# A change to a kernel

A Trainium2 kernel in raw Bass. Each change is traced through the code before it is run; then its result is given, and at the end why.

## The inputs

From the reference program:

~~~python
kernel_name = 'mk_xattn_ffn_d1_seqx_r2_a4f768'
~~~

The reference program's inputs, by name, type and shape:

~~~text
x: float32 [2, 2048, 512]
ctx_1024: float32 [2, 77, 512]
mask_SxS2_bk1: bool [2048, 77]
L0_xattn_q_w: float32 [512, 512]
L0_xattn_q_b: float32 [512]
L0_xattn_k_w: float32 [512, 512]
L0_xattn_k_b: float32 [512]
L0_xattn_v_w: float32 [512, 512]
L0_xattn_v_b: float32 [512]
L0_xattn_o_w: float32 [512, 512]
L0_xattn_o_b: float32 [512]
L0_ffn_gate_w: float32 [8, 512]
L0_ffn_gate_up_proj: float32 [8, 512, 1024]
L0_ffn_down_proj: float32 [8, 512, 512]
~~~

## The kernel

This version passes the check below. Parts that the changes do not touch are left out, as marked.

~~~python
from contextlib import ExitStack
import concourse.bass as bass
from concourse import mybir
P = 128
F32 = mybir.dt.float32
F32R = mybir.dt.float32r
BF16 = mybir.dt.bfloat16
I32 = mybir.dt.int32
U32 = mybir.dt.uint32
U8 = mybir.dt.uint8
ALU = mybir.AluOpType
ACT = mybir.ActivationFunctionType
AX = mybir.AxisListType
B, S, D = 2, 2048, 512
KEYS, HEADS, HD = 77, 16, 32
KP = KEYS + 1
E, FF = 8, 512
LN_EPS, TOPK_EPS = 1e-5, 1e-9
C = D // P
HG = P // HD
J = HEADS // HG
GK = HG * KP
M = 3
MK = GK // M
VC = P + HG
TILES = B * S // P
GT = 4
GROUPS = TILES // GT
ROW = D + 1 + E
MINT = 3
REG = B * S + MINT * P
NOBODY = 8191
WCH = 6
MAXT = 2 * TILES + MINT * E
SCALE = 1.0 / float(HD) ** 0.5
MASKED = -1e30
assert GK % M == 0 and GK % 2 == 0
def build(nc, x, ctxT, mask, wq, q_b, wk, k_b, wv, v_b, wo, o_b, gw, gu, dn, out):
    with ExitStack() as ctx:
        def sb(name, shape, dt=F32):
            return ctx.enter_context(nc.sbuf_tensor(name, shape, dt))
        def sem(name):
            return ctx.enter_context(nc.semaphore(name))
        slots = nc.dram_tensor("slots", [E * REG, ROW], F32, kind="Internal").ap()
        xr_rows = x.rearrange("b s d -> (b s) d")
        out_rows = out.rearrange("b s d -> (b s) d")
        WE = C * (2 * FF) + C * D
        ops = sb("ops", [P, 4 * WE], F32R)
        CD = C * GT * P
        def part(at, inner):
            v = ops[:, at:at + 2 * CD].rearrange("p (h c n) -> p h c n", h=2, c=C)
            assert v.shape[3] == inner
            return v
# ... lines 54 to 71 left out
        SMW = HEADS * KP
# ... lines 73 to 75 left out
        h2T = stage[:, c_at + 2 * D:c_at + 3 * D]
        wraw = stage[:, :].rearrange("p (w n) -> p w n", w=WCH)
        xres = sb("xres", [P, 2, D])
        x2 = sb("x2", [P, 2, D])
        rows = sb("rows", [P, 2, GT, ROW])
# ... lines 81 to 83 left out
        ident = sb("ident", [P, P])
        tri = sb("tri", [P, P], BF16)
        ones = sb("ones", [P, P], BF16)
        ones1 = sb("ones1", [1, P])
        gw_s = sb("gw_s", [P, C, E])
        qb_s = sb("qb_s", [P, J])
        kb_s = sb("kb_s", [P, J])
        vb_s = x2[0:1, 1, :]
        ob_s = sb("ob_s", [P, D])
        hsel = sb("hsel", [P, M, HG])
        toki = sb("toki", [P, TILES], U32)
        iota8i = sb("iota8i", [P, E], I32)
        iota8 = sb("iota8", [P, E])
# ... lines 97 to 105 left out
        lg = sb("lg", [P, 2, GT, E])
        top = sb("top", [P, GT, E])
        topi = sb("topi", [P, GT, E], U32)
        topf = sb("topf", [P, GT, 2])
        hot = sb("hot", [P, 2, GT, E])
        picked = sb("picked", [P, GT + 1, E], BF16)
        dif = sb("dif", [P, GT, E])
        ex = sb("ex", [P, GT, E])
        zs = sb("zs", [P, GT, 1])
        rz = sb("rz", [P, GT, 1])
        pp = sb("pp", [P, GT, 2])
        count = sb("count", [P, E])
        slot = sb("slot", [P, GT, E])
        tmp = sb("tmp", [P, GT, E])
        slotf = sb("slotf", [P, 2, GT])
        sloti = sb("sloti", [P, 2, 2, GT], U32)
        ntok = sb("ntok", [P, E], I32)
# ... lines 123 to 133 left out
        bT, bQ, bS0, bS1, bP0, bP1, bV, bO = (
            ctx.enter_context(nc.psum_tensor(n, [P, 512], F32))
            for n in ("bT", "bQ", "bS0", "bS1", "bP0", "bP1", "bV", "bO"))
        bS, bP = [bS0, bS1], [bP0, bP1]
        names = """ld_wq ld_wo ld_wk ld_wv ld_ctx ld_mask ld_small mraw_set ctx_pad consts const_tiles
        cr_done wq_hi wq_lo wo_hi wo_lo kp kp_out kz k_hi k_lo vp v_tmp v_hi v_lo v_ones mask_done tok_done
        ln1 rs1d nm1d xn tx xh xl qp qh ql sp ma mxd sub ex_done pt ph pl pv rc cn tc ch cl op
        xb x2d ln2 rs2d nm2d hn th h2 rt lgd route dif_d exr hot_d rank
        counts pads zrow cchain
        rw whi wlo gt sgd th2 hh hl up hm tx2 rxh rxl dnp gat accd sct mshift m0""".split()
        s = {n: sem(n) for n in names}
# ... lines 145 to 147 left out
        scat = [sem(f"scat{i}") for i in range(GT)]
        w_in = [sem(f"w_in{i}") for i in range(WCH)]
        def rows_of(g, i):
            return (i // 2) * S + (2 * g + i % 2) * P
        block = ctx.enter_context(nc.Block())
        def has(t):
            return 0 <= t < TILES
        ROUTE_STEPS = 27
        STEPS = range(-9, TILES + 8)
        @block.sync
        def _(sp):
            sp.dma_start(stage[:, 0:4 * D].rearrange("p (c n) -> p c n", c=C),
# ... lines 160 to 166 left out
            def load_x(t):
                g, i = t // GT, t % GT
                if t >= 4:
                    sp.wait_ge(s["tx"], t - 3)
                elif i == 0:
                    sp.wait_ge(s["wq_hi"], 1)
                    sp.wait_ge(s["wq_lo"], 1)
                sp.dma_start(xin[:, i, :], xr_rows[bass.ds(rows_of(g, i), P), :]).then_inc(x_in[i], 16)
# ... lines 175 to 190 left out
            def load_w(e, ch):
                n = e * WCH + ch
                if n >= WCH:
                    sp.wait_ge(s["wlo"], n - WCH + 1)
                if ch < 4:
                    src = gu[e, ch * P:(ch + 1) * P, :]
                    sp.dma_start(wraw[:, ch, :], src).then_inc(w_in[ch], 16)
                else:
                    src = dn[e].rearrange("(c p) n -> p c n", p=P)[:, 2 * (ch - 4):2 * (ch - 4) + 2, :]
                    sp.dma_start(wraw[:, ch, :].rearrange("p (c n) -> p c n", c=2), src).then_inc(w_in[ch], 16)
# ... lines 201 to 214 left out
            def load_rows(e, k, t):
                if not isinstance(t, int) or t > 0:
                    sp.wait_ge(s["tx2"], t)
                    sp.wait_ge(s["m0"], t)
                sp.dma_start(rowb, slots[bass.ds(k * P + e * REG, P), :]).then_inc(s["rw"], 16)
# ... lines 220 to 232 left out
        def _(pool):
# ... lines 234 to 257 left out
            g_.iota(firsti[:, :], pattern=[[REG, E]], base=0, channel_multiplier=0).then_inc(s["tok_done"], 1)
            g_.memset(picked[:, GT, :], 0.0).then_inc(s["const_tiles"], 1)
            def rstd(t, ve, rs, mv, nm, from_, rsd, nmd, per):
                i = t % 4
                pool.wait_ge(s[from_], per * t + per)
                g_.tensor_tensor(rs[:, i, :], ve[:, i, :], mhalf[:, :], ALU.pow).then_inc(s[rsd], 1)
                pool.wait_ge(s[rsd], t + 1)
                g_.tensor_scalar(nm[:, i, :], mv[:, i, 0:1], rs[:, i, 0:1], -1.0, ALU.mult, ALU.mult).then_inc(s[nmd], 1)
            for st in STEPS:
                if has(st - 3):
                    rstd(st - 3, ve2, rs2, mv2, nm2, "ln2", "rs2d", "nm2d", 3)
                if has(st - 1):
                    t = st - 1
                    if t == 0:
                        pool.wait_ge(s["ld_small"], 16 * 5)
                    pool.wait_ge(xr_in[t % 2], 16 * (t // 2 + 1))
                    g_.tensor_tensor(xres[:, t % 2, :], xres[:, t % 2, :], ob_s[:, :], ALU.add).then_inc(s["xb"], 1)
                if has(st + 9):
                    if st + 9 == 0:
# ... lines 277 to 280 left out
                    v = smx[:, st % 2, :].rearrange("p (h n) -> p h n", h=HEADS)
                    g_.tensor_tensor(v, v, mxs[:, st % 2, :, None].broadcast_to([P, HEADS, KP]),
                                     ALU.subtract).then_inc(s["sub"], 1)
                if has(st - 8):
                    g2, i = (st - 8) // GT, (st - 8) % GT
                    if i == 0:
                        pool.wait_ge(s["route"], ROUTE_STEPS * (g2 + 1))
                    if g2:
                        pool.wait_ge(scat[i], 16 * 2 * g2)
                    for k in range(2):
                        pool.indirect_dma_start(
                            out=slots[:, :], out_offset=bass.IndirectOffsetOnAxis(ap=sloti[:, g2 % 2, k, i:i + 1], axis=0),
                            in_=rows[:, g2 % 2, i, :], in_offset=None).then_inc(scat[i], 16)
            for q in x_st:
                pool.wait_ge(q, 16 * TILES // 2)
            g_.memset(padrow[:, :], 0.0).then_inc(s["zrow"], 1)
            pool.wait_ge(s["zrow"], 1)
            g_.memset(padrow[:, D:D + 1].bitcast(U32), NOBODY).then_inc(s["zrow"], 1)
            g_.memset(got, 0.0).then_inc(s["zrow"], 1)
            pool.wait_ge(s["zrow"], 3)
            def combine(t):
                pool.indirect_dma_start(
                    out=got, out_offset=None, in_=out_rows[:, :],
                    in_offset=bass.IndirectOffsetOnAxis(ap=meta[2][:, 0:1], axis=0),
                    bounds_check=B * S - 1, oob_is_err=False).then_inc(s["gat"], 16)
                pool.wait_ge(s["accd"], t + 1)
                g_.tensor_tensor(idle[:, :], zero[:, 0:1], zero[:, 0:1], ALU.add)
                pool.indirect_dma_start(
                    out=out_rows[:, :], out_offset=bass.IndirectOffsetOnAxis(ap=meta[2][:, 0:1], axis=0),
                    in_=acc, in_offset=None,
                    bounds_check=B * S - 1, oob_is_err=False).then_inc(s["sct"], 16)
                pool.wait_ge(s["sct"], 16 * t + 16)
            def move(to, of):
                return g_.tensor_tensor(meta[to][:, :], meta[of][:, :], zero[:, :], ALU.add)
            def shift(t):
                pool.wait_ge(s["m0"], t + 2)
                move(2, 1).then_inc(s["mshift"], 1)
                pool.wait_ge(s["mshift"], 2 * t + 1)
                move(1, 0).then_inc(s["mshift"], 1)
# ... lines 320 to 333 left out
        def _(act):
            a = nc.scalar
            def copy(o, i):
                return a.activation(o, i, ACT.Copy)
            cx = rflat[:, 4 * D:4 * D + C * B * KP].rearrange("p (c b n) -> p c b n", c=C, b=B)
            def ph(t, j):
                n = 4 * t + j
                act.wait_ge(s["pt"], n + 1)
                if n >= 2:
                    act.wait_ge(s["pv"], n - 1)
                copy(pT[0:MK, j % 2, 0, :], bP[j % 2][0:MK, 0:M * P]).then_inc(s["ph"], 1)
# ... lines 345 to 372 left out
            def norm(t, dst, src, rs, nm):
                i = t % 4
                return a.activation(dst, src, ACT.Identity, scale=rs[:, i, 0:1], bias=nm[:, i, 0:1])
            for st in STEPS:
# ... lines 377 to 414 left out
                if has(st - 3):
                    act.wait_ge(s["th"], st - 2)
                    if st - 3 >= 1:
                        act.wait_ge(s["rt"], st - 3)
                    copy(h2T, bT[:, :]).then_inc(s["h2"], 1)
                if has(st + 9):
                    t = st + 9
                    act.wait_ge(s["nm1d"], t + 1)
                    norm(t, xin[:, t % 4, :], xin[:, t % 4, :], rs1, nm1).then_inc(s["xn"], 1)
                gr = (st - 6) // GT
                if (st - 6) % GT == 0 and 0 <= gr < GROUPS:
                    act.wait_ge(s["dif_d"], gr + 1)
                    a.activation(ex[:, :, :], dif[:, :, :], ACT.Exp).then_inc(s["exr"], 1)
            def split_hi(e, ch):
                n = e * WCH + ch
                act.wait_ge(w_in[ch], 16 * (e + 1))
                w = e % 2
                dst = (w_gu[w][0][:, ch, :] if ch < 4 else
                       w_dn[w][0][:, 2 * (ch - 4):2 * (ch - 4) + 2, :].rearrange("p c n -> p (c n)"))
                copy(dst, wraw[:, ch, :]).then_inc(s["whi"], 1)
            act.wait_ge(s["qp"], 4 * GROUPS)
            for ch in range(WCH):
                split_hi(0, ch)
            act.wait_ge(s["op"], TILES)
            act.wait_ge(s["counts"], 1)
            def silu(t):
                act.wait_ge(s["gt"], t + 1)
                if not isinstance(t, int) or t > 0:
                    act.wait_ge(s["hm"], t)
                a.activation(sg, bS0[:, :], ACT.Silu).then_inc(s["sgd"], 1)
            def hidden_hi(p):
                act.wait_ge(s["th2"], p + 1)
                if not isinstance(p, int) or p > 0:
                    act.wait_ge(s["dnp"], p)
                copy(hT[:, 0, :], bT[:, :]).then_inc(s["hh"], 1)
            def rows_hi(t):
                act.wait_ge(s["tx2"], t + 1)
                if not isinstance(t, int) or t > 0:
                    act.wait_ge(s["up"], t)
                copy(rT[:, 0, :], bQ[:, :]).then_inc(s["rxh"], 1)
            rows_hi(0)
            for e in range(E):
                cnt = act.value_load(ntile[0:1, e:e + 1], min_val=MINT, max_val=B * S // P)
                before = act.value_load(tbase[0:1, e:e + 1], min_val=0, max_val=MAXT) if e else -1
                for k in range(2):
                    p = before + k
                    silu(p + 1)
                    if e or k:
                        hidden_hi(p)
                    rows_hi(p + 2)
                    if e + 1 < E:
                        if k == 0 and e:
                            act.wait_ge(s["dnp"], p + 1)
                        for ch in range(3 * k, 3 * k + 3):
                            split_hi(e + 1, ch)
                with act.Fori(1, cnt - 1) as k:
                    p = before + 1 + k
                    silu(p + 1)
# ... lines 473 to 477 left out
        def _(dve):
            v = nc.vector
            def f(ap):
                return ap.bitcast(F32)
            def lo(dst, full, hi):
                return v.tensor_tensor(dst, full, f(hi), ALU.subtract)
# ... lines 484 to 498 left out
            def ln(t, src, stt, mv, ve, name):
                i = t % 4
                v.bn_stats(stt[:, i, :], src).then_inc(s[name], 1)
                dve.wait_ge(s[name], 3 * t + 1)
                v.bn_aggr(mv[:, i, :], stt[:, i, :]).then_inc(s[name], 1)
                dve.wait_ge(s[name], 3 * t + 2)
                v.tensor_scalar(ve[:, i, :], mv[:, i, 1:2], LN_EPS, None, ALU.add).then_inc(s[name], 1)
            def ln_x(t):
                dve.wait_ge(x_in[t % 4], 16 * (t // 4 + 1))
                ln(t, xin[:, t % 4, :], st1, mv1, ve1, "ln1")
# ... lines 509 to 540 left out
            def pl(t, j):
                dve.wait_ge(s["ph"], 4 * t + j + 1)
                lo(pT[0:MK, j % 2, 1, :], bP[j % 2][0:MK, 0:M * P], pT[0:MK, j % 2, 0, :]).then_inc(s["pl"], 1)
            def mask_add(t, j):
                dve.wait_ge(s["sp"], 4 * t + j + 1)
                if t >= 2 and j == 0:
                    dve.wait_ge(s["pt"], 4 * (t - 1))
                if t == 0 and j == 0:
                    dve.wait_ge(s["wo_lo"], 1)
                    dve.wait_ge(s["kp"], J)
                g, i = t // GT, t % GT
                mt = 2 * g + i % 2
                v.tensor_tensor(smx[:, t % 2, j * GK:(j + 1) * GK].rearrange("p (h n) -> p h n", h=HG),
                                bS[j % 2][:, 0:GK].rearrange("p (h n) -> p h n", h=HG),
                                mbias[:, bass.ds(mt, 1), :].broadcast_to([P, HG, KP]), ALU.add).then_inc(s["ma"], 1)
            def context(t, h):
                dve.wait_ge(s["pv"], 4 * t + 2 * h + 2)
                pvv = bV[:, 0:2 * VC].rearrange("p (j n) -> p j n", j=2)
                v.reciprocal(rden[:, h], pvv[:, :, P:VC]).then_inc(s["rc"], 1)
                dve.wait_ge(s["rc"], 2 * t + h + 1)
                if t >= 2 and h == 0:
                    dve.wait_ge(s["tc"], t - 1)
                v.tensor_tensor(ctok[:, t % 2, h * 256:(h + 1) * 256].rearrange("p (j h n) -> p j h n", j=2, h=HG),
                                pvv[:, :, 0:P].rearrange("p j (h n) -> p j h n", h=HG),
                                rden[:, h, :, :, None].broadcast_to([P, 2, HG, HD]), ALU.mult).then_inc(s["cn"], 1)
            def route_1(g):
                n = [ROUTE_STEPS * g]
                def link(ins):
                    n[0] += 1
                    ins.then_inc(s["route"], 1)
                    dve.wait_ge(s["route"], n[0])
                for i in range(GT):
                    r = v.max(top[:, i, :], lg[:, g % 2, i, :])
                    if i == GT - 1:
                        link(r)
                    else:
                        r.then_inc(s["route"], 1)
                        n[0] += 1
                for i in range(GT):
                    r = v.max_index(topi[:, i, :], top[:, i, :], lg[:, g % 2, i, :])
                    if i == GT - 1:
                        link(r)
                    else:
                        r.then_inc(s["route"], 1)
                        n[0] += 1
                v.tensor_tensor(dif[:, :, :], top[:, :, :], top[:, :, 0:1].broadcast_to([P, GT, E]),
                                ALU.subtract).then_inc(s["dif_d"], 1)
                link(v.tensor_copy(topf[:, :, :], topi[:, :, 0:2]))
                for k in range(2):
                    r = v.tensor_tensor(hot[:, k], iota8[:, None, :].broadcast_to([P, GT, E]),
                                        topf[:, :, k:k + 1].broadcast_to([P, GT, E]), ALU.is_equal)
                link(r)
                v.tensor_tensor(picked[:, 0:GT, :], hot[:, 0], hot[:, 1], ALU.add).then_inc(s["hot_d"], 1)
                return n[0]
            def route_2(g, at):
                n = [at]
                def link(ins):
                    n[0] += 1
                    ins.then_inc(s["route"], 1)
                    dve.wait_ge(s["route"], n[0])
                q = g % 2
                dve.wait_ge(s["exr"], g + 1)
                link(v.tensor_reduce(zs[:, :, 0], ex[:, :, :], AX.X, ALU.add))
                link(v.reciprocal(rz[:, :, 0], zs[:, :, 0]))
                link(v.tensor_tensor(pp[:, :, :], ex[:, :, 0:2], rz[:, :, :].broadcast_to([P, GT, 2]), ALU.mult))
                for _ in range(2):
                    link(v.scalar_tensor_tensor(zs[:, :, 0], pp[:, :, 0], TOPK_EPS, pp[:, :, 1], ALU.add, ALU.add))
                    link(v.reciprocal(rz[:, :, 0], zs[:, :, 0]))
                    link(v.tensor_tensor(pp[:, :, :], pp[:, :, :], rz[:, :, :].broadcast_to([P, GT, 2]), ALU.mult))
                link(v.tensor_tensor(tmp[:, :, :], hot[:, 0], pp[:, :, 0:1].broadcast_to([P, GT, E]), ALU.mult))
                link(v.tensor_tensor(slot[:, :, :], hot[:, 1], pp[:, :, 1:2].broadcast_to([P, GT, E]), ALU.mult))
                v.tensor_tensor(rows[:, q, :, D + 1:ROW], tmp[:, :, :], slot[:, :, :], ALU.add)
                link(v.tensor_copy(rows[:, q, :, D].bitcast(U32), toki[:, bass.ds(g * GT, GT)]))
                dve.wait_ge(s["rank"], g + 1)
                v.tensor_tensor(slot[:, :, :], bT[:, 0:GT * E].rearrange("p (t e) -> p t e", t=GT),
                                count[:, None, :].broadcast_to([P, GT, E]), ALU.add).then_inc(s["hot_d"], 1)
                dve.wait_ge(s["hot_d"], 3 * g + 2)
                v.tensor_tensor(count[:, :], count[:, :], bT[:, GT * E:GT * E + E], ALU.add).then_inc(s["hot_d"], 1)
                for k in range(2):
                    link(v.tensor_tensor(tmp[:, :, :], slot[:, :, :], hot[:, k], ALU.mult))
                    link(v.tensor_reduce(slotf[:, k, :], tmp[:, :, :], AX.X, ALU.add))
                v.tensor_copy(sloti[:, q, :, :], slotf[:, :, :]).then_inc(s["route"], 1)
                assert n[0] + 1 == ROUTE_STEPS * (g + 1)
            at = 0
            for st in STEPS:
                g, i = st // GT, st % GT
                if has(st):
# ... lines 628 to 649 left out
                if 0 <= gq < GROUPS:
                    dve.wait_ge(s["qh"], 4 * gq + i + 1)
                    v.scalar_tensor_tensor(qT[gq % 2][:, 1, i, :], bQ[:, :], qb_s[:, i:i + 1], f(qT[gq % 2][:, 0, i, :]),
                                           ALU.add, ALU.subtract).then_inc(s["ql"], 1)
                if has(st - 2):
                    dve.wait_ge(s["ch"], st - 1)
                    lo(cT[:, 1, :], bT[:, :], cT[:, 0, :]).then_inc(s["cl"], 1)
                if has(st - 1):
                    context(st - 1, 0)
                    pl(st - 1, 2)
                    pl(st - 1, 3)
                if has(st - 2):
                    t = st - 2
                    dve.wait_ge(s["op"], t + 1)
                    dve.wait_ge(s["xb"], t + 1)
                    if t >= 2:
                        dve.wait_ge(x_st[t % 2], 16 * (t // 2))
                        dve.wait_ge(s["hn"], t - 1)
                    v.tensor_tensor(x2[:, t % 2, :], bO[:, :], xres[:, t % 2, :], ALU.add).then_inc(s["x2d"], 1)
                    dve.wait_ge(s["x2d"], t + 1)
                    ln(t, x2[:, t % 2, :], st2, mv2, ve2, "ln2")
                if has(st - 1):
                    context(st - 1, 1)
                if has(st - 3):
                    t = st - 3
                    dve.wait_ge(s["rt"], t + 1)
                    v.tensor_copy(lg[:, (t // GT) % 2, t % GT, :], bT[:, 0:E]).then_inc(s["lgd"], 1)
                    dve.wait_ge(s["lgd"], t + 1)
                gr = (st - 6) // GT
                if (st - 6) % GT == 0 and 0 <= gr < GROUPS:
                    at = route_1(gr)
                gr = (st - 7) // GT
                if (st - 7) % GT == 0 and 0 <= gr < GROUPS:
                    route_2(gr, at)
            dve.wait_ge(s["hot_d"], 3 * GROUPS)
            v.tensor_tensor(ntok[:, :], count[:, :], first[:, :], ALU.subtract).then_inc(s["cchain"], 1)
            dve.wait_ge(s["cchain"], 1)
            v.tensor_scalar(ntile[:, :], ntok[:, :], float(P - 1), None, ALU.add).then_inc(s["cchain"], 1)
            dve.wait_ge(s["cchain"], 2)
            v.tensor_scalar(ntile[:, :], ntile[:, :], 7, None, ALU.logical_shift_right).then_inc(s["cchain"], 1)
            dve.wait_ge(s["cchain"], 3)
            v.tensor_scalar(ntile[:, :], ntile[:, :], float(MINT), None, ALU.max).then_inc(s["cchain"], 1)
            v.memset(tbase[:, 0:1], -1).then_inc(s["cchain"], 1)
            for e in range(E):
# ... lines 694 to 697 left out
            def split_lo(e, ch):
                n = e * WCH + ch
                dve.wait_ge(s["whi"], n + 1)
                w = e % 2
                def at_(h):
                    return (w_gu[w][h][:, ch, :] if ch < 4 else
                            w_dn[w][h][:, 2 * (ch - 4):2 * (ch - 4) + 2, :].rearrange("p c n -> p (c n)"))
                lo(at_(1), wraw[:, ch, :], at_(0)).then_inc(s["wlo"], 1)
            for ch in range(WCH):
                split_lo(0, ch)
            def rows_lo(p):
                dve.wait_ge(s["rxh"], p + 3)
                lo(rT[:, 1, :], bQ[:, :], rT[:, 0, :]).then_inc(s["rxl"], 1)
                if not isinstance(p, int) or p > -1:
                    dve.wait_ge(s["mshift"], 2 * p + 2)
                elif p == -1:
                    dve.wait_ge(s["zrow"], 5)
                v.tensor_copy(meta[0][:, :], rowb[:, D:ROW].bitcast(U32)).then_inc(s["m0"], 1)
            def hidden_lo(p):
                dve.wait_ge(s["hh"], p + 1)
                lo(hT[:, 1, :], bT[:, :], hT[:, 0, :]).then_inc(s["hl"], 1)
            def hidden(t):
                dve.wait_ge(s["sgd"], t + 1)
                dve.wait_ge(s["up"], t + 1)
                dve.wait_ge(s["th2"], t) if not isinstance(t, int) or t > 0 else None
                v.tensor_tensor(hid, bS1[:, :], sg, ALU.mult).then_inc(s["hm"], 1)
            def accumulate(e, p):
                dve.wait_ge(s["dnp"], p + 1)
                dve.wait_ge(s["gat"], 16 * p + 16)
                v.scalar_tensor_tensor(acc, bO[:, :], meta[2][:, 1 + e:2 + e].bitcast(F32), got, ALU.mult, ALU.add).then_inc(s["accd"], 1)
            rows_lo(-2)
            for e in range(E):
                cnt = dve.value_load(ntile[0:1, e:e + 1], min_val=MINT, max_val=B * S // P)
                before = dve.value_load(tbase[0:1, e:e + 1], min_val=0, max_val=MAXT) if e else -1
                for k in range(2):
                    p = before + k
                    if e or k:
                        hidden_lo(p)
                    hidden(p + 1)
                    rows_lo(p)
                    if e or k:
                        accumulate(e if k else e - 1, p)
                    if e + 1 < E:
                        for ch in range(3 * k, 3 * k + 3):
                            split_lo(e + 1, ch)
                with dve.Fori(1, cnt - 1) as k:
                    p = before + 1 + k
                    hidden_lo(p)
# ... lines 746 to 752 left out
        def _(pe):
            te = nc.tensor
            def three(o, ws, xs, n):
                for c in range(n):
                    for at, (a, b) in enumerate(((0, 0), (0, 1), (1, 0))):
                        r = te.matmul(o, ws(a, c), xs(b, c), start=(c == 0 and at == 0),
                                      stop=(c == n - 1 and at == 2))
                return r
            def transposes(bank, src):
                for c in range(C):
                    r = te.transpose(bank[:, c * P:(c + 1) * P], src[:, c * P:(c + 1) * P], ident[:, :])
                return r
# ... lines 765 to 792 left out
            def scores(t, j):
                g, b = t // GT, (t % GT) // 2
                if t % GT == 0 and j == 0:
                    pe.wait_ge(s["ql"], 4 * (g + 1))
                if t == 0 and j == 0:
                    pe.wait_ge(s["k_lo"], J * HG)
                n = 4 * t + j
                if n >= 2:
                    pe.wait_ge(s["ma"], n - 1)
                cs = slice((t % GT) * P, (t % GT + 1) * P)
                q = qT[g % 2]
                three(bS[j % 2][:, 0:GK], lambda h, c: q[:, h, j, cs], lambda h, c: kbd[:, h, b, j, :], 1).then_inc(s["sp"], 1)
            def probs_T(t, j):
                n = 4 * t + j
                if j == 0:
                    pe.wait_ge(s["ex_done"], t + 1)
                if n >= 2:
                    pe.wait_ge(s["pl"], n - 1)
                for m in range(M):
                    at = j * GK + m * MK
                    r = te.transpose(bP[j % 2][0:MK, m * P:(m + 1) * P], smx[:, t % 2, at:at + MK], ident[:, :])
                r.then_inc(s["pt"], 1)
            def values(t, j):
                b = (t % GT) // 2
                pe.wait_ge(s["pl"], 4 * t + j + 1)
                if j % 2 == 0 and (t or j):
                    pe.wait_ge(s["cn"], 2 * t + j // 2)
                if t == 0 and j == 0:
                    pe.wait_ge(s["v_lo"], B * M)
                three(bV[:, (j % 2) * VC:(j % 2 + 1) * VC],
                      lambda h, m: pT[0:MK, j % 2, h, m * P:(m + 1) * P],
                      lambda h, m: vbd[0:MK, h, b, j, m, :], M).then_inc(s["pv"], 1)
            for st in STEPS:
# ... lines 826 to 831 left out
                if has(st + 8):
                    t = st + 8
                    if t == 0:
                        pe.wait_ge(s["const_tiles"], 7)
                    pe.wait_ge(s["xn"], t + 1)
                    if st - 4 >= 0:
                        pe.wait_ge(s["lgd"], st - 3)
                    if (st - 8) % GT == 0 and st - 8 >= 0:
                        pe.wait_ge(s["hot_d"], 3 * ((st - 8) // GT + 1))
                    if t >= 1:
                        pe.wait_ge(s["xl"], t)
                    transposes(bT, xin[:, t % 4, :]).then_inc(s["tx"], 1)
                if has(st):
                    scores(st, 2)
# ... lines 846 to 859 left out
                if has(st - 2):
                    t = st - 2
                    pe.wait_ge(s["cn"], 2 * t + 2)
                    pe.wait_ge(s["xl"], min(TILES, st + 9))
                    if not has(st + 8):
                        pe.wait_ge(s["lgd"], st - 3) if st - 3 > 0 else None
                        if (st - 8) % GT == 0 and st - 8 >= 0:
                            pe.wait_ge(s["hot_d"], 3 * ((st - 8) // GT + 1))
                    transposes(bT, ctok[:, t % 2, :]).then_inc(s["tc"], 1)
                if has(st - 1):
                    values(st - 1, 0)
# ... lines 871 to 873 left out
                if has(st - 3):
                    t = st - 3
                    pe.wait_ge(s["hn"], t + 1)
                    pe.wait_ge(s["cl"], min(TILES, st - 1))
                    if t >= 1:
                        pe.wait_ge(s["lgd"], t)
                    transposes(bT, rows[:, (t // GT) % 2, t % GT, 0:D]).then_inc(s["th"], 1)
                if has(st - 2):
                    t = st - 2
                    pe.wait_ge(s["cl"], t + 1)
                    if t >= 1:
                        pe.wait_ge(s["x2d"], t)
                    if t == 0:
                        pe.wait_ge(s["wo_lo"], 1)
                    three(bO[:, :], lambda h, c: cT[:, h, c * P:(c + 1) * P], lambda h, c: wo_s[:, h, c, :], C).then_inc(s["op"], 1)
                if has(st - 1):
                    values(st - 1, 2)
                    values(st - 1, 3)
                if has(st - 3):
                    t = st - 3
                    pe.wait_ge(s["h2"], t + 1)
                    for c in range(C):
                        r = te.matmul(bT[:, 0:E], h2T[:, c * P:(c + 1) * P], gw_s[:, c, :], start=(c == 0), stop=(c == C - 1))
                    r.then_inc(s["rt"], 1)
                gr = (st - 7) // GT
                if (st - 7) % GT == 0 and 0 <= gr < GROUPS:
                    pe.wait_ge(s["hot_d"], 3 * gr + 1)
                    if has(st - 3):
                        pe.wait_ge(s["lgd"], st - 2)
                    rk = bT[:, 0:(GT + 1) * E].rearrange("p (t e) -> p t e", e=E)
                    te.matmul(rk, tri[:, :], picked[:, :, :], start=True, stop=False)
                    for j in range(GT):
                        r = te.matmul(rk[:, j + 1:GT + 1, :], ones[:, :],
                                      picked[:, j:j + 1, :].broadcast_to([P, GT - j, E]), start=False, stop=(j == GT - 1))
                    r.then_inc(s["rank"], 1)
            pe.wait_ge(s["counts"], 1)
            def rows_T(t):
                pe.wait_ge(s["rw"], 16 * t + 16)
                if not isinstance(t, int) or t > 0:
                    pe.wait_ge(s["rxl"], t)
                transposes(bQ, rowb[:, 0:D]).then_inc(s["tx2"], 1)
            def half(t, w, u):
                cs = slice(u * FF, (u + 1) * FF)
                return three(bS[u][:, :], lambda h, c: rT[:, h, c * P:(c + 1) * P], lambda h, c: w_gu[w][h][:, c, cs], C)
            def gates(t, w):
                pe.wait_ge(s["rxl"], t + 1)
                if not isinstance(t, int) or t > 0:
                    pe.wait_ge(s["sgd"], t)
                half(t, w, 0).then_inc(s["gt"], 1)
            def hidden_T(p):
                pe.wait_ge(s["hm"], p + 1)
                if not isinstance(p, int) or p > 0:
                    pe.wait_ge(s["hl"], p)
                transposes(bT, hid).then_inc(s["th2"], 1)
            def ups(t, w):
                half(t, w, 1).then_inc(s["up"], 1)
            def down(p, w):
                pe.wait_ge(s["hl"], p + 1)
                if not isinstance(p, int) or p > 0:
                    pe.wait_ge(s["accd"], p)
                three(bO[:, :], lambda h, c: hT[:, h, c * P:(c + 1) * P], lambda h, c: w_dn[w][h][:, c, :], C).then_inc(s["dnp"], 1)
# ... lines 935 to 959 left out
_INS = ["x", "ctxT", "mask", "wq", "q_b", "wk", "k_b", "wv", "v_b", "wo", "o_b", "gw", "gu", "dn"]
def kernel(x, ctx_1024, mask_SxS2_bk1, L0_xattn_q_w, L0_xattn_q_b, L0_xattn_k_w, L0_xattn_k_b,
# ... lines 962 to 966 left out
    def rows_first(a):
        a = np.asarray(a)
        return np.ascontiguousarray(a.reshape(-1, P, a.shape[1]).transpose(1, 0, 2))
    def by_head_group(b):
        return np.ascontiguousarray(np.asarray(b).reshape(J, P).T)
    def turned(w):
        return rows_first(np.asarray(w).T)
# ... lines 974 to 983 left out
    for name in _INS:
        a = np.ascontiguousarray(given[name])
        arrays[f"in_{name}"] = a
        args.append(nc.dram_tensor(f"in_{name}", a.shape, mybir.dt.from_np(a.dtype), kind="ExternalInput").ap())
    args.append(nc.dram_tensor("out_0", (B, S, D), F32, kind="ExternalOutput").ap())
# ... lines 989 to 992 left out
~~~

## The check

Each version is built for the chip and then run in the instruction-level simulator with its race detector on. The run must end, and the outputs must be finite and agree with the reference within bounds. A version can fail by a data race, a semaphore race, a deadlock, NaN or inf, wrong values, a read of memory that it has not written, or a refusal by the build. The simulator fills memory that was never written with NaN and refuses most reads of bytes that still belong to an earlier tile.

## Change 1, to the kernel above

~~~diff
--- before.py
+++ after.py
@@ -84,11 +84,11 @@
         ident = sb("ident", [P, P])
         tri = sb("tri", [P, P], BF16)
         ones = sb("ones", [P, P], BF16)
-        ones1 = sb("ones1", [1, P])
         gw_s = sb("gw_s", [P, C, E])
         qb_s = sb("qb_s", [P, J])
         kb_s = sb("kb_s", [P, J])
         vb_s = x2[0:1, 1, :]
+        ones1 = x2[0:1, 0, 2 * P:3 * P]
         ob_s = sb("ob_s", [P, D])
         hsel = sb("hsel", [P, M, HG])
         toki = sb("toki", [P, TILES], U32)
@@ -114,9 +114,10 @@
         zs = sb("zs", [P, GT, 1])
         rz = sb("rz", [P, GT, 1])
         pp = sb("pp", [P, GT, 2])
+        rank = sb("rank", [P, GT + 1, E])
         count = sb("count", [P, E])
         slot = sb("slot", [P, GT, E])
-        tmp = sb("tmp", [P, GT, E])
+        tmp = sb("tmp", [P, 2, GT, E])
         slotf = sb("slotf", [P, 2, GT])
         sloti = sb("sloti", [P, 2, 2, GT], U32)
         ntok = sb("ntok", [P, E], I32)
@@ -135,10 +136,12 @@
             ctx.enter_context(nc.psum_tensor(n, [P, 512], F32))
             for n in ("bT", "bQ", "bS0", "bS1", "bP0", "bP1", "bV", "bO"))
         bS, bP = [bS0, bS1], [bP0, bP1]
+        LOGITS = bO[:, 0:E]
+        RANK = bO[:, E:E + (GT + 1) * E].rearrange("p (t e) -> p t e", e=E)
         names = """ld_wq ld_wo ld_wk ld_wv ld_ctx ld_mask ld_small mraw_set ctx_pad consts const_tiles
         cr_done wq_hi wq_lo wo_hi wo_lo kp kp_out kz k_hi k_lo vp v_tmp v_hi v_lo v_ones mask_done tok_done
         ln1 rs1d nm1d xn tx xh xl qp qh ql sp ma mxd sub ex_done pt ph pl pv rc cn tc ch cl op
-        xb x2d ln2 rs2d nm2d hn th h2 rt lgd route dif_d exr hot_d rank
+        xb x2d ln2 rs2d nm2d hn th h2 rt lgd route dif_d exr hot_d rank rank_d
         counts pads zrow cchain
         rw whi wlo gt sgd th2 hh hl up hm tx2 rxh rxl dnp gat accd sct mshift m0""".split()
         s = {n: sem(n) for n in names}
@@ -152,8 +155,8 @@
         block = ctx.enter_context(nc.Block())
         def has(t):
             return 0 <= t < TILES
-        ROUTE_STEPS = 27
-        STEPS = range(-9, TILES + 8)
+        ROUTE_STEPS = 2 * GT + 20
+        STEPS = range(-9, TILES + 10)
         @block.sync
         def _(sp):
             sp.dma_start(stage[:, 0:4 * D].rearrange("p (c n) -> p c n", c=C),
@@ -266,6 +269,16 @@
             for st in STEPS:
                 if has(st - 3):
                     rstd(st - 3, ve2, rs2, mv2, nm2, "ln2", "rs2d", "nm2d", 3)
+                if has(st - 10):
+                    gs, i = (st - 10) // GT, (st - 10) % GT
+                    if i == 0:
+                        pool.wait_ge(s["route"], ROUTE_STEPS * (gs + 1))
+                    if gs:
+                        pool.wait_ge(scat[i], 16 * 2 * gs)
+                    for k in range(2):
+                        pool.indirect_dma_start(
+                            out=slots[:, :], out_offset=bass.IndirectOffsetOnAxis(ap=sloti[:, gs % 2, k, i:i + 1], axis=0),
+                            in_=rows[:, gs % 2, i, :], in_offset=None).then_inc(scat[i], 16)
                 if has(st - 1):
                     t = st - 1
                     if t == 0:
@@ -281,16 +294,6 @@
                     v = smx[:, st % 2, :].rearrange("p (h n) -> p h n", h=HEADS)
                     g_.tensor_tensor(v, v, mxs[:, st % 2, :, None].broadcast_to([P, HEADS, KP]),
                                      ALU.subtract).then_inc(s["sub"], 1)
-                if has(st - 8):
-                    g2, i = (st - 8) // GT, (st - 8) % GT
-                    if i == 0:
-                        pool.wait_ge(s["route"], ROUTE_STEPS * (g2 + 1))
-                    if g2:
-                        pool.wait_ge(scat[i], 16 * 2 * g2)
-                    for k in range(2):
-                        pool.indirect_dma_start(
-                            out=slots[:, :], out_offset=bass.IndirectOffsetOnAxis(ap=sloti[:, g2 % 2, k, i:i + 1], axis=0),
-                            in_=rows[:, g2 % 2, i, :], in_offset=None).then_inc(scat[i], 16)
             for q in x_st:
                 pool.wait_ge(q, 16 * TILES // 2)
             g_.memset(padrow[:, :], 0.0).then_inc(s["zrow"], 1)
@@ -421,8 +424,8 @@
                     t = st + 9
                     act.wait_ge(s["nm1d"], t + 1)
                     norm(t, xin[:, t % 4, :], xin[:, t % 4, :], rs1, nm1).then_inc(s["xn"], 1)
-                gr = (st - 6) // GT
-                if (st - 6) % GT == 0 and 0 <= gr < GROUPS:
+                gr = (st - 7) // GT
+                if (st - 7) % GT == 0 and 0 <= gr < GROUPS:
                     act.wait_ge(s["dif_d"], gr + 1)
                     a.activation(ex[:, :, :], dif[:, :, :], ACT.Exp).then_inc(s["exr"], 1)
             def split_hi(e, ch):
@@ -461,12 +464,16 @@
                     silu(p + 1)
                     if e or k:
                         hidden_hi(p)
+                    if e + 1 < E:
+                        if k == 0 and e:
+                            act.wait_ge(s["up"], p + 1)
+                        split_hi(e + 1, 3 * k)
                     rows_hi(p + 2)
                     if e + 1 < E:
-                        if k == 0 and e:
-                            act.wait_ge(s["dnp"], p + 1)
-                        for ch in range(3 * k, 3 * k + 3):
-                            split_hi(e + 1, ch)
+                        if k == 1 and e:
+                            act.wait_ge(s["dnp"], p)
+                        split_hi(e + 1, 3 * k + 1)
+                        split_hi(e + 1, 3 * k + 2)
                 with act.Fori(1, cnt - 1) as k:
                     p = before + 1 + k
                     silu(p + 1)
@@ -563,65 +570,60 @@
                 v.tensor_tensor(ctok[:, t % 2, h * 256:(h + 1) * 256].rearrange("p (j h n) -> p j h n", j=2, h=HG),
                                 pvv[:, :, 0:P].rearrange("p j (h n) -> p j h n", h=HG),
                                 rden[:, h, :, :, None].broadcast_to([P, 2, HG, HD]), ALU.mult).then_inc(s["cn"], 1)
-            def route_1(g):
-                n = [ROUTE_STEPS * g]
-                def link(ins):
-                    n[0] += 1
-                    ins.then_inc(s["route"], 1)
-                    dve.wait_ge(s["route"], n[0])
+            def route_choice(g):
+                n = ROUTE_STEPS * g
+                dve.wait_ge(s["lgd"], GT * (g + 1))
                 for i in range(GT):
-                    r = v.max(top[:, i, :], lg[:, g % 2, i, :])
-                    if i == GT - 1:
-                        link(r)
-                    else:
-                        r.then_inc(s["route"], 1)
-                        n[0] += 1
+                    v.max(top[:, i, :], lg[:, g % 2, i, :]).then_inc(s["route"], 1)
+                dve.wait_ge(s["route"], n + GT)
                 for i in range(GT):
-                    r = v.max_index(topi[:, i, :], top[:, i, :], lg[:, g % 2, i, :])
-                    if i == GT - 1:
-                        link(r)
-                    else:
-                        r.then_inc(s["route"], 1)
-                        n[0] += 1
+                    v.max_index(topi[:, i, :], top[:, i, :], lg[:, g % 2, i, :]).then_inc(s["route"], 1)
                 v.tensor_tensor(dif[:, :, :], top[:, :, :], top[:, :, 0:1].broadcast_to([P, GT, E]),
                                 ALU.subtract).then_inc(s["dif_d"], 1)
-                link(v.tensor_copy(topf[:, :, :], topi[:, :, 0:2]))
+                dve.wait_ge(s["route"], n + 2 * GT)
+                v.tensor_copy(topf[:, :, :], topi[:, :, 0:2]).then_inc(s["route"], 1)
+                dve.wait_ge(s["route"], n + 2 * GT + 1)
                 for k in range(2):
-                    r = v.tensor_tensor(hot[:, k], iota8[:, None, :].broadcast_to([P, GT, E]),
-                                        topf[:, :, k:k + 1].broadcast_to([P, GT, E]), ALU.is_equal)
-                link(r)
+                    v.tensor_tensor(hot[:, k], iota8[:, None, :].broadcast_to([P, GT, E]),
+                                    topf[:, :, k:k + 1].broadcast_to([P, GT, E]), ALU.is_equal).then_inc(s["route"], 1)
+                dve.wait_ge(s["route"], n + 2 * GT + 3)
                 v.tensor_tensor(picked[:, 0:GT, :], hot[:, 0], hot[:, 1], ALU.add).then_inc(s["hot_d"], 1)
-                return n[0]
-            def route_2(g, at):
-                n = [at]
-                def link(ins):
-                    n[0] += 1
-                    ins.then_inc(s["route"], 1)
-                    dve.wait_ge(s["route"], n[0])
+            def route_weights(g):
+                n = ROUTE_STEPS * g + 2 * GT + 3
                 q = g % 2
                 dve.wait_ge(s["exr"], g + 1)
-                link(v.tensor_reduce(zs[:, :, 0], ex[:, :, :], AX.X, ALU.add))
-                link(v.reciprocal(rz[:, :, 0], zs[:, :, 0]))
-                link(v.tensor_tensor(pp[:, :, :], ex[:, :, 0:2], rz[:, :, :].broadcast_to([P, GT, 2]), ALU.mult))
-                for _ in range(2):
-                    link(v.scalar_tensor_tensor(zs[:, :, 0], pp[:, :, 0], TOPK_EPS, pp[:, :, 1], ALU.add, ALU.add))
-                    link(v.reciprocal(rz[:, :, 0], zs[:, :, 0]))
-                    link(v.tensor_tensor(pp[:, :, :], pp[:, :, :], rz[:, :, :].broadcast_to([P, GT, 2]), ALU.mult))
-                link(v.tensor_tensor(tmp[:, :, :], hot[:, 0], pp[:, :, 0:1].broadcast_to([P, GT, E]), ALU.mult))
-                link(v.tensor_tensor(slot[:, :, :], hot[:, 1], pp[:, :, 1:2].broadcast_to([P, GT, E]), ALU.mult))
-                v.tensor_tensor(rows[:, q, :, D + 1:ROW], tmp[:, :, :], slot[:, :, :], ALU.add)
-                link(v.tensor_copy(rows[:, q, :, D].bitcast(U32), toki[:, bass.ds(g * GT, GT)]))
-                dve.wait_ge(s["rank"], g + 1)
-                v.tensor_tensor(slot[:, :, :], bT[:, 0:GT * E].rearrange("p (t e) -> p t e", t=GT),
+                v.tensor_reduce(zs[:, :, 0], ex[:, :, :], AX.X, ALU.add).then_inc(s["route"], 1)
+                dve.wait_ge(s["route"], n + 1)
+                v.reciprocal(rz[:, :, 0], zs[:, :, 0]).then_inc(s["route"], 1)
+                dve.wait_ge(s["route"], n + 2)
+                v.tensor_tensor(pp[:, :, :], ex[:, :, 0:2], rz[:, :, :].broadcast_to([P, GT, 2]), ALU.mult).then_inc(s["route"], 1)
+                for r in range(2):
+                    dve.wait_ge(s["route"], n + 3 * r + 3)
+                    v.scalar_tensor_tensor(zs[:, :, 0], pp[:, :, 0], TOPK_EPS, pp[:, :, 1], ALU.add, ALU.add).then_inc(s["route"], 1)
+                    dve.wait_ge(s["route"], n + 3 * r + 4)
+                    v.reciprocal(rz[:, :, 0], zs[:, :, 0]).then_inc(s["route"], 1)
+                    dve.wait_ge(s["route"], n + 3 * r + 5)
+                    v.tensor_tensor(pp[:, :, :], pp[:, :, :], rz[:, :, :].broadcast_to([P, GT, 2]), ALU.mult).then_inc(s["route"], 1)
+                dve.wait_ge(s["route"], n + 9)
+                for k in range(2):
+                    v.tensor_tensor(tmp[:, k], hot[:, k], pp[:, :, k:k + 1].broadcast_to([P, GT, E]), ALU.mult).then_inc(s["route"], 1)
+                v.tensor_copy(rows[:, q, :, D].bitcast(U32), toki[:, bass.ds(g * GT, GT)]).then_inc(s["route"], 1)
+                dve.wait_ge(s["route"], n + 11)
+                v.tensor_tensor(rows[:, q, :, D + 1:ROW], tmp[:, 0], tmp[:, 1], ALU.add).then_inc(s["route"], 1)
+            def route_slots(g):
+                n = ROUTE_STEPS * g + 2 * GT + 16
+                dve.wait_ge(s["rank_d"], g + 1)
+                v.tensor_tensor(slot[:, :, :], rank[:, 0:GT, :],
                                 count[:, None, :].broadcast_to([P, GT, E]), ALU.add).then_inc(s["hot_d"], 1)
                 dve.wait_ge(s["hot_d"], 3 * g + 2)
-                v.tensor_tensor(count[:, :], count[:, :], bT[:, GT * E:GT * E + E], ALU.add).then_inc(s["hot_d"], 1)
+                v.tensor_tensor(count[:, :], count[:, :], rank[:, GT, :], ALU.add).then_inc(s["hot_d"], 1)
+                dve.wait_ge(s["route"], n)
                 for k in range(2):
-                    link(v.tensor_tensor(tmp[:, :, :], slot[:, :, :], hot[:, k], ALU.mult))
-                    link(v.tensor_reduce(slotf[:, k, :], tmp[:, :, :], AX.X, ALU.add))
-                v.tensor_copy(sloti[:, q, :, :], slotf[:, :, :]).then_inc(s["route"], 1)
-                assert n[0] + 1 == ROUTE_STEPS * (g + 1)
-            at = 0
+                    v.tensor_tensor(tmp[:, k], slot[:, :, :], hot[:, k], ALU.mult).then_inc(s["route"], 1)
+                dve.wait_ge(s["route"], n + 2)
+                v.tensor_reduce(slotf[:, :, :], tmp[:, :, :, :], AX.X, ALU.add).then_inc(s["route"], 1)
+                dve.wait_ge(s["route"], n + 3)
+                v.tensor_copy(sloti[:, g % 2, :, :], slotf[:, :, :]).then_inc(s["route"], 1)
             for st in STEPS:
                 g, i = st // GT, st % GT
                 if has(st):
@@ -658,6 +660,12 @@
                     context(st - 1, 0)
                     pl(st - 1, 2)
                     pl(st - 1, 3)
+                if (st - 7) % GT == 0 and has(st - 7):
+                    route_choice((st - 7) // GT)
+                if (st - 8) % GT == 0 and has(st - 8):
+                    route_weights((st - 8) // GT)
+                if (st - 9) % GT == 0 and has(st - 9):
+                    route_slots((st - 9) // GT)
                 if has(st - 2):
                     t = st - 2
                     dve.wait_ge(s["op"], t + 1)
@@ -673,14 +681,12 @@
                 if has(st - 3):
                     t = st - 3
                     dve.wait_ge(s["rt"], t + 1)
-                    v.tensor_copy(lg[:, (t // GT) % 2, t % GT, :], bT[:, 0:E]).then_inc(s["lgd"], 1)
-                    dve.wait_ge(s["lgd"], t + 1)
-                gr = (st - 6) // GT
-                if (st - 6) % GT == 0 and 0 <= gr < GROUPS:
-                    at = route_1(gr)
-                gr = (st - 7) // GT
-                if (st - 7) % GT == 0 and 0 <= gr < GROUPS:
-                    route_2(gr, at)
+                    if (st - 7) % GT == 0 and has(st - 7):
+                        dve.wait_ge(s["rank"], (st - 7) // GT + 1)
+                    v.tensor_copy(lg[:, (t // GT) % 2, t % GT, :], LOGITS).then_inc(s["lgd"], 1)
+                if (st - 7) % GT == 0 and has(st - 7):
+                    dve.wait_ge(s["rank"], (st - 7) // GT + 1)
+                    v.tensor_copy(rank[:, :, :], RANK).then_inc(s["rank_d"], 1)
             dve.wait_ge(s["hot_d"], 3 * GROUPS)
             v.tensor_tensor(ntok[:, :], count[:, :], first[:, :], ALU.subtract).then_inc(s["cchain"], 1)
             dve.wait_ge(s["cchain"], 1)
@@ -733,13 +739,16 @@
                     p = before + k
                     if e or k:
                         hidden_lo(p)
+                    if e + 1 < E:
+                        split_lo(e + 1, 3 * k)
                     hidden(p + 1)
                     rows_lo(p)
+                    if e + 1 < E:
+                        split_lo(e + 1, 3 * k + 1)
                     if e or k:
                         accumulate(e if k else e - 1, p)
                     if e + 1 < E:
-                        for ch in range(3 * k, 3 * k + 3):
-                            split_lo(e + 1, ch)
+                        split_lo(e + 1, 3 * k + 2)
                 with dve.Fori(1, cnt - 1) as k:
                     p = before + 1 + k
                     hidden_lo(p)
@@ -834,10 +843,6 @@
                     if t == 0:
                         pe.wait_ge(s["const_tiles"], 7)
                     pe.wait_ge(s["xn"], t + 1)
-                    if st - 4 >= 0:
-                        pe.wait_ge(s["lgd"], st - 3)
-                    if (st - 8) % GT == 0 and st - 8 >= 0:
-                        pe.wait_ge(s["hot_d"], 3 * ((st - 8) // GT + 1))
                     if t >= 1:
                         pe.wait_ge(s["xl"], t)
                     transposes(bT, xin[:, t % 4, :]).then_inc(s["tx"], 1)
@@ -861,10 +866,6 @@
                     t = st - 2
                     pe.wait_ge(s["cn"], 2 * t + 2)
                     pe.wait_ge(s["xl"], min(TILES, st + 9))
-                    if not has(st + 8):
-                        pe.wait_ge(s["lgd"], st - 3) if st - 3 > 0 else None
-                        if (st - 8) % GT == 0 and st - 8 >= 0:
-                            pe.wait_ge(s["hot_d"], 3 * ((st - 8) // GT + 1))
                     transposes(bT, ctok[:, t % 2, :]).then_inc(s["tc"], 1)
                 if has(st - 1):
                     values(st - 1, 0)
@@ -875,14 +876,14 @@
                     t = st - 3
                     pe.wait_ge(s["hn"], t + 1)
                     pe.wait_ge(s["cl"], min(TILES, st - 1))
-                    if t >= 1:
-                        pe.wait_ge(s["lgd"], t)
                     transposes(bT, rows[:, (t // GT) % 2, t % GT, 0:D]).then_inc(s["th"], 1)
                 if has(st - 2):
                     t = st - 2
                     pe.wait_ge(s["cl"], t + 1)
-                    if t >= 1:
-                        pe.wait_ge(s["x2d"], t)
+                    if t >= 2:
+                        pe.wait_ge(s["lgd"], t - 1)
+                    if (st - 8) % GT == 0 and has(st - 8):
+                        pe.wait_ge(s["rank_d"], (st - 8) // GT + 1)
                     if t == 0:
                         pe.wait_ge(s["wo_lo"], 1)
                     three(bO[:, :], lambda h, c: cT[:, h, c * P:(c + 1) * P], lambda h, c: wo_s[:, h, c, :], C).then_inc(s["op"], 1)
@@ -892,18 +893,17 @@
                 if has(st - 3):
                     t = st - 3
                     pe.wait_ge(s["h2"], t + 1)
+                    pe.wait_ge(s["x2d"], min(TILES, st - 1))
                     for c in range(C):
-                        r = te.matmul(bT[:, 0:E], h2T[:, c * P:(c + 1) * P], gw_s[:, c, :], start=(c == 0), stop=(c == C - 1))
+                        r = te.matmul(LOGITS, h2T[:, c * P:(c + 1) * P], gw_s[:, c, :], start=(c == 0), stop=(c == C - 1))
                     r.then_inc(s["rt"], 1)
                 gr = (st - 7) // GT
                 if (st - 7) % GT == 0 and 0 <= gr < GROUPS:
                     pe.wait_ge(s["hot_d"], 3 * gr + 1)
-                    if has(st - 3):
-                        pe.wait_ge(s["lgd"], st - 2)
-                    rk = bT[:, 0:(GT + 1) * E].rearrange("p (t e) -> p t e", e=E)
-                    te.matmul(rk, tri[:, :], picked[:, :, :], start=True, stop=False)
+                    pe.wait_ge(s["lgd"], st - 3)
+                    te.matmul(RANK, tri[:, :], picked[:, :, :], start=True, stop=False)
                     for j in range(GT):
-                        r = te.matmul(rk[:, j + 1:GT + 1, :], ones[:, :],
+                        r = te.matmul(RANK[:, j + 1:GT + 1, :], ones[:, :],
                                       picked[:, j:j + 1, :].broadcast_to([P, GT - j, E]), start=False, stop=(j == GT - 1))
                     r.then_inc(s["rank"], 1)
             pe.wait_ge(s["counts"], 1)
~~~

### Trace

1. The hunks in order.
 - `ones1` leaves its own tensor for `x2[0:1, 0, 2*P:3*P]`.
 - New SBUF `rank` is added; `tmp` gains a dim of 2.
 - `LOGITS` is bO columns 0:8 and `RANK` is bO columns 8:48; semaphore `rank_d` is added.
 - `ROUTE_STEPS` becomes 28, and STEPS ends at 41.
 - Pool scatters move from st-8 to st-10 and sit earlier in the step.
 - ACT's Exp moves from st-6 to st-7.
 - ACT's `split_hi` order and its `up`/`dnp` waits change.
 - DVE routing is cut into choice (st-7), weights (st-8) and slots (st-9), and a `rank` copy is added.
 - DVE's `split_lo` order changes.
 - PE drops the `lgd`/`hot_d` waits before bT writes, and bO writes get new waits.

2. Space and operands. `ones1` frees 512 B per partition; `rank` costs 160 B and `tmp` 128 B, so the sum falls. `ones1` is still [1,128]. `slotf[:, :, :]` is [P,2,4] and matches the X reduction of `tmp` [P,2,4,8]. A tensor and a semaphore now share the name "rank"; the printed code gives no rule against it.

3. Can x2 overwrite `ones1` too early? The first printed x2[:,0] write is at st=2 after `dve.wait_ge(s["op"], 1)`. PE's earlier matmuls complete in program order by the Trainium skill's TensorE page, so a setup matmul reading `ones1` before op 0 is finished. The memset and the uses of `ones1` lie in left-out lines, as would any other alias inside x2[0:1,0].

4. Route counts for g=0. Four max (4), four max_index (8), topf (9), two hot (11). Weights: 3 + 6 gives 20, two tmp 22, toki copy 23, rows add 24. Slots: two tmp 26, reduce 27, sloti 28. That matches 2*4+20, with bases 11 and 24. The wait `n + 11` asks for 22 with 23 possible. The increments all come from DVE, a strict FIFO, so 22 means both tmp products are done. Closed by arithmetic.

5. Reuse across groups. `top` is read by dif, and `exr` covers that read before the next max. `tmp` in slots waits route 24, past the rows add. Does the next slots call read `count` before its update ends? The update is hot_d 3g+3 and the next picked is 3g+4. PE waits `3 * gr + 1`, then `rank`, then DVE's copy and `rank_d`, so the update is ordered. The same chain protects the `rank` buffer from being overwritten while read.

6. bT after the removed waits. Its steady-state readers are xh/xl, ch/cl and h2. The next xin transpose waits `xl`; ctok waits `xl`; the row transpose waits `cl` at min(32, st-1). Is ACT's h2 copy finished before the next step writes bT? PE waits `h2` t+1 before the logits in the same step, so yes. The removed `lgd`/`hot_d` waits guarded only reads now made from bO or `rank`.

7. bO, first trips. At st=2, op 0 writes bO. At st=3, op 1 writes again with `x2d` removed and no `lgd` wait, since t=1. Could DVE still be reading op 0? PE has just waited `hn` 1, and hn 0 needs ln2 statistics, which DVE starts after `dve.wait_ge(s["x2d"], 1)`. That orders it. The logits then wait x2d ≥ 2, so op 1 has been read before columns 0:8 change. At st=4, op 2 waits lgd 1, and that copy follows x2 of tile 1.

8. bO, middle trip st=7. Op 5 waits lgd 4; logits 4 wait x2d 6; rank waits hot_d 1 and lgd 4. DVE waits rt 5 and also rank 1 before it copies LOGITS, so no bank conflict arises with PE's RANK writes. At st=8, op 6 waits lgd 5 and rank_d 1. RANK's `start=True` clears written bits of the whole bank while LOGITS is unread. The Trainium skill's PSUM page says bits, not data, are cleared, and the logits group is already complete. The first RANK matmul covers all 40 columns, so later additions have a set base.

9. Last trip. st=35 has no tile st-3; rank waits lgd 32, which is reached at st=34, where x2d 32 was also awaited. Slots 7 run at st=37 and the last scatter, tile 31, at st=41. The range contains both.

10. Cycle check in the step loop. At st=7 DVE's choice needs lgd 4 from st=6; it releases `dif_d` and `hot_d` before waiting for op 5. PE's op waits cl 6, which DVE gives before the choice, and lgd 4. PE then needs x2d 6, which DVE gives before waiting for rank. Weights at st=8 need ACT's Exp from step 7, released mid-step by DVE. Pool at st=10 needs route 28, finished by DVE at st=9. No cycle appears.

11. Scatter delay. Tile i of group g scatters at 4g+10+i; the same `rows` place is normalised again for step 4g+11+i. One step remains. The writer of `rows` and its `scat` wait are left out. The passing kernel also needs such a wait, and waiting for that scatter does not loop back, because Pool's issue precedes it. Metadata and `sloti` rewrites follow the new group's lgd, hence its hn, hence that scatter wait.

12. Expert weights. For e≥1, k=0, p is the last tile of expert e-1. `act.wait_ge(s["up"], p + 1)` frees the w_gu buffer, and chunks 0, 1 and 2 are all gate/up. At k=1 chunk 3 is gate/up too; chunks 4 and 5 wait dnp ≥ before+1, the down product of the same last tile. DVE's low halves wait `whi`, so they inherit this.

13. Does the earlier split loop? ACT reaches `split_hi(e+1, 3k)` after silu(p+1) and hidden_hi(p), needing hm ≤ p+1, which hidden(p) already gave. DVE's split_lo before hidden(p+1) therefore waits only on ACT and the weight load. `split_lo(e+1, 3k+1)` follows rows_hi(p+2), needing rxl ≤ p+2 and up p+2, neither given by accumulate(p). The remaining edge is SP: if a `load_w(e+1, 0)` stood behind a row load needing the m0 of this same rows_lo(p), a cycle would form. SP's order is left out; `load_w` itself needs only the wlo of the previous expert.

14. Forecast. No printed line gives a fault. The riskiest new access is the bO sharing, closed by `pe.wait_ge(s["x2d"], min(TILES, st - 1))`, the lgd/rank_d waits before op, and DVE's rank wait before reading LOGITS. The residual risks are SP's unseen load order, which would deadlock, and an unseen x2 alias. A pass is the forecast.

Verdict before the run: it passes the check (chance of passing: 80 in 100).

### Result

The version failed with a data race.

~~~text
PsumBankConflict: PSUM bank conflict (core 0): PE WRITE(bO) and the earlier DVE READ(bO) both use PSUM bank 7, partitions 0-31, and nothing orders them: the earlier instruction is DVE instruction #1068 and engine PE is only synchronized with DVE instructions through #1067.
Prior Instruction I-5815 : DVE TensorCopy wait:S[rt]>=31 out=[dt.float32@lg_set+48:[[64, 128], [1, 8]]] in=[dt.float32@bO_set:[[512, 128], [1, 8]]]  update:S[lgd]++1
Current Instruction I-10990 :  PE Matmult wait:S[x2d]>=32 out=[dt.float32@bO_set:[[512, 128], [1, 8]]] in=[dt.float32@gw_s_set:[[32, 128], [1, 8]], dt.float32@stage_set+5568:[[6144, 128], [1, 128]]] start_tensor_calc=True stop_tensor_calc=False tile_size=(128, 128) tile_position=(0, 0) 
~~~

## Trying a fix

The message sets PE's first LOGITS matmul, waiting for x2d 32, against DVE's earlier LOGITS copy, which waits for rt 31 and raises lgd to 31. That copy is tile 30, read at st=33; the write is tile 31, at st=34. Normally op of tile st-2 precedes the logits and waits lgd st-3, so it covers the previous copy. At st=34 `has(st - 2)` is false: no op, no lgd wait. The x2d count stops at `min(TILES, st - 1)`, 32, reached at st=33 before the copy. The change moved logits into bO and removed the unconditional row-transpose wait on lgd. A repair must order each logits write after the preceding copy, so it belongs directly before the logits. RANK at st=35 already waits lgd 32.

~~~diff
--- before.py
+++ after.py
@@ -895,4 +895,6 @@
                     pe.wait_ge(s["h2"], t + 1)
                     pe.wait_ge(s["x2d"], min(TILES, st - 1))
+                    if t >= 1:
+                        pe.wait_ge(s["lgd"], t)
                     for c in range(C):
                         r = te.matmul(LOGITS, h2T[:, c * P:(c + 1) * P], gw_s[:, c, :], start=(c == 0), stop=(c == C - 1))
~~~

Tile t's logits now wait for t finished copies, hence for tile t-1's read; at st=34 that is lgd 31. DVE issues that copy in the preceding step and needs only rt 31 there, so no cycle arises; earlier trips already had this count through op. No space or increment changes. The expert loop was not exercised beyond this stop, and SP's left-out load order could still deadlock against the earlier weight splits. That keeps the chance below certainty. Chance of passing: 85 in 100.

The patched version passed the check.

The pass confirms the missing order and ends the forecast's concern about SP's left-out loads on this run; the patched version was not run on a chip. The patch cures the fault. Through st=33 the new wait repeats what op gave, so no part of the change is given up. "Unconditional" is false: the removed row-transpose wait stood under `if t >= 1:`.

## Why change 1 failed

The rule is that of the Trainium skill's PSUM page: semaphore-guard by bank and quadrant. Before the change, the wait `pe.wait_ge(s["lgd"], t)` ahead of the row transpose ran in the same steps as the logits, the drain included. Missing order can harm a chip through a collision (wrong reads, status 1004) or overwritten logits; whether the accesses overlap in time there was not tested.

The trace in hindsight. Step 9's counts hold, but it started the "last trip" at st=35, where "rank waits lgd 32, which is reached at st=34". It never asked what PE waits for before writing the logits at st=34, the only step with a logits block but no op block.

Step 7 checked st=2, 3 and 4, and step 8 checked st=7 and 8. Neither asked whether the wait borrowed from op lasts through the drain. Step 6 said the removed waits "guarded only reads now made from bO or `rank`", but did not follow those reads to their new bank's next writer.

Step 14 then named "the lgd/rank_d waits before op" as closing the sharing, although they sit under `if has(st - 2)` while the logits sit under `if has(st - 3)`. Putting st=34 into both conditions exposes the gap. DVE's order, x2 add first and LOGITS copy later in the step, shows that at st=34 x2d 32 cannot stand in for lgd 31. Step 14's "No printed line gives a fault" was therefore false.

To carry over. When a pipelined loop moves a PSUM result to a bank shared with another stage, check each access's wait against the other engines' last accesses to that bank and quadrant in every step, and above all in the drain steps, where the block holding a borrowed wait may no longer run.
